# A change to a kernel

A Trainium2 kernel in raw Bass. Each change is traced through the code before it is run; then its result is given, and at the end why.

## The inputs

From the reference program:

~~~python
kernel_name = 'mk_flamingo_gated_d2_seqx_r8_6879a9'
~~~

The reference program's inputs, by name, type and shape:

~~~text
x: float32 [128, 64, 128]
ctx_1024: float32 [128, 64, 128]
mask_1x1xSxS2_ik0: int32 [1, 1, 64, 64]
mask_BxSxS2_ik1: int32 [128, 64, 64]
g_xattn: float32 [2]
g_ffn: float32 [2]
L0_xattn_wq_w: float32 [128, 128]
L0_xattn_wq_b: float32 [128]
L0_xattn_wk_w: float32 [128, 128]
L0_xattn_wk_b: float32 [128]
L0_xattn_wv_w: float32 [128, 128]
L0_xattn_wv_b: float32 [128]
L0_xattn_wo_w: float32 [128, 128]
L0_xattn_wo_b: float32 [128]
L0_ffn_Wr: float32 [128, 8]
L0_ffn_Wu: float32 [7, 128, 512]
L0_ffn_Wg: float32 [7, 128, 512]
L0_ffn_Wd: float32 [7, 512, 128]
L0_ffn_Wu_s: float32 [128, 512]
L0_ffn_Wg_s: float32 [128, 512]
L0_ffn_Wd_s: float32 [512, 128]
L1_ffn_Wg: float32 [128, 8]
L1_ffn_W1: float32 [8, 128, 512]
L1_ffn_b1: float32 [8, 512]
L1_ffn_W2: float32 [8, 512, 128]
L1_ffn_b2: float32 [8, 128]
~~~

## The kernel

This version passes the check below. Parts that the changes do not touch are left out, as marked.

~~~python
from contextlib import ExitStack
import numpy as np
import concourse.bass as bass
from concourse import mybir
F32 = mybir.dt.float32
I32 = mybir.dt.int32
ALU = mybir.AluOpType
ACT = mybir.ActivationFunctionType
AX = mybir.AxisListType
P = 128
SEQ = 64
BATCH = 128
D = 128
HEADS = 16
DK = D // HEADS
TOKENS = BATCH * SEQ
TILES = TOKENS // P
CHUNK = 4
CHUNKS = TILES // CHUNK
E = 8
F = 512
FB = F // P
# ... lines 23 to 25 left out
SLOTS = (TOKENS // P + E, 2 * TOKENS // P + E)
MAX_SLOTS = max(SLOTS)
C_IDENT, C_TRI, C_ONES = 0, P, 2 * P
C_HEAD = 3 * P
C_HALF = C_HEAD + 4
# ... lines 31 to 37 stand in the diff
    c[:, C_TRI:C_TRI + P] = np.triu(np.ones((P, P)), 1)
    c[:, C_ONES:C_ONES + P] = 1.0
    c[:, C_HEAD:C_HEAD + 4] = (np.arange(P)[:, None] % 32) // DK == np.arange(4)
    c[:, C_HALF:C_HALF + 2] = np.arange(P)[:, None] // (P // 2) == np.arange(2)
# ... lines 42 to 47 stand in the diff
    shape = list(ap.shape)
    shape[dim] = n
    return ap.broadcast_to(shape)
def pipeline(eng, tiles, unroll, stages, peeled=2):
    last = max(lag for lag, _ in stages)
# ... lines 53 to 65 left out
def reused(t, buffers):
    return not isinstance(t, int) or t >= buffers
def absorb(eng, ticks):
    eng.sem_inc(ticks, 1)
class Chain:
    def __init__(self, eng, sem):
        self.eng, self.sem, self.n = eng, sem, 0
    def __call__(self, instruction):
        self.n += 1
        instruction.then_inc(self.sem, 1)
        self.eng.wait_ge(self.sem, self.n)
# ... lines 77 to 80 left out
        counted = ctx.enter_context(nc.semaphore("inputs_counted"))
        block = ctx.enter_context(nc.Block())
        @block.sync
        def _(sp):
            n = 0
            xv = k.x_in.rearrange("(t p) d -> p t d", p=P)
            for a in range(0, TILES, TILES // 4):
                sp.dma_start(k.x[:, a:a + TILES // 4, :], xv[:, a:a + TILES // 4, :]).then_inc(arrived, 16)
                n += 1
            sp.dma_start(k.const[:], k.const_in).then_inc(arrived, 16)
            sp.dma_start(k.gates[:, 0:2], k.g_xattn.partition_broadcast(P)).then_inc(arrived, 16)
            sp.dma_start(k.gates[:, 2:4], k.g_ffn.partition_broadcast(P)).then_inc(arrived, 16)
            sp.wait_ge(arrived, 16 * (n + 3))
        @block.vector
        def _(dve):
            dve.wait_ge(arrived, 16 * 7)
            with dve.Fori(0, TILES // 16) as it:
                for i in range(16):
                    gather_stats(nc, k, 16 * it + i).then_inc(counted, 1)
            dve.wait_ge(counted, TILES)
        @block.scalar
        def _(act):
            act.wait_ge(arrived, 16 * 7)
            nc.scalar.activation(k.gates[:], k.gates[:], ACT.Tanh).then_inc(ready, 1)
def gather_stats(nc, k, t):
    return nc.vector.bn_stats(k.stats[:, bass.ds(t, 1), :].rearrange("p a s -> p (a s)"),
                              k.x[:, bass.ds(t, 1), :].rearrange("p a s -> p (a s)"))
def layer_stats(nc, k, name):
    with ExitStack() as ctx:
        def sb(n, shape):
            return ctx.enter_context(nc.sbuf_tensor(f"{name}_{n}", shape, F32))
        stats = k.stats
        a, b, c, v = (sb(n, [P, TILES]) for n in ("a", "b", "c", "v"))
        steps = ctx.enter_context(nc.semaphore(f"{name}_steps"))
        var_ready = ctx.enter_context(nc.semaphore(f"{name}_var_ready"))
        root_ready = ctx.enter_context(nc.semaphore(f"{name}_root_ready"))
        block = ctx.enter_context(nc.Block())
# ... lines 118 to 135 left out
        def _(act):
            act.wait_ge(var_ready, 1)
            nc.scalar.activation(a[:], v[:], ACT.Sqrt).then_inc(root_ready, 1)
def normalize(nc, k, out, t):
    return nc.vector.tensor_scalar(out, k.x[:, bass.ds(t, 1), :].rearrange("p a d -> p (a d)"),
                                   k.mean[:, bass.ds(t, 1)], k.rstd[:, bass.ds(t, 1)],
                                   ALU.subtract, ALU.mult)
def project(nc, k, layer):
    first = layer == 0
    with ExitStack() as ctx:
        def sb(n, shape, dt=F32):
            return ctx.enter_context(nc.sbuf_tensor(f"pj{layer}_{n}", shape, dt))
        def ps(n):
            return ctx.enter_context(nc.psum_tensor(f"pj{layer}_{n}", [P, 512], F32))
        def sem(n):
            return ctx.enter_context(nc.semaphore(f"pj{layer}_{n}"))
        xn = [sb(f"xn{i}", [P, CHUNK, D]) for i in range(2)]
        xt = [sb(f"xt{i}", [P, CHUNK * P]) for i in range(2)]
# ... lines 154 to 166 left out
        setup = sem("setup")
        steps = sem("steps")
# ... lines 169 to 171 left out
        normed, transposed, xt_ready = sem("normed"), sem("transposed"), sem("xt_ready")
        q_done, k_done, v_done = sem("q_done"), sem("k_done"), sem("v_done")
        q_ready, k_ready, v_ready = sem("q_ready"), sem("k_ready"), sem("v_ready")
        stored = [sem(f"stored{i}") for i in range(2)]
        outs = 3 if first else 1
        block = ctx.enter_context(nc.Block())
# ... lines 178 to 188 left out
            def load(it, par):
                c = 2 * it + par
                if reused(c, 2):
                    sp.wait_ge(v_done, c - 1)
                sp.dma_start(ctxt[par][:], k.ctxt_in[:, bass.ts(c, 512)]).then_inc(ctx_in[par], 16)
            def store(it, par):
                c = 2 * it + par
                sp.wait_ge(q_ready, c + 1)
                sp.dma_start(k.qt[:, bass.ts(c, 512)], q_sb[par][:]).then_inc(stored[par], 16)
                if first:
                    sp.wait_ge(k_ready, c + 1)
                    sp.dma_start(k.kt[:, bass.ts(c, 512)], k_sb[par][:]).then_inc(stored[par], 16)
                    sp.wait_ge(v_ready, c + 1)
                    sp.dma_start(k.v.rearrange("(t p) d -> p t d", p=P)[:, bass.ts(c, CHUNK), :],
                                 v_sb[par][:]).then_inc(stored[par], 16)
# ... lines 204 to 220 left out
            def norm(it, par):
                c = 2 * it + par
                if reused(c, 2):
                    dve.wait_ge(transposed, c - 1)
                for j in range(CHUNK):
                    normalize(nc, k, xn[par][:, j, :], c * CHUNK + j).then_inc(normed, 1)
# ... lines 227 to 305 left out
def attend(nc, k, layer):
    first = layer == 0
    HALF = P // 2
    LOAD = 4
    U = 2 * LOAD
    with ExitStack() as ctx:
        def sb(n, shape, dt=F32):
            return ctx.enter_context(nc.sbuf_tensor(f"at{layer}_{n}", shape, dt))
        def ps(n, shape):
            return ctx.enter_context(nc.psum_tensor(f"at{layer}_{n}", shape, F32))
        def sem(n):
            return ctx.enter_context(nc.semaphore(f"at{layer}_{n}"))
# ... lines 318 to 326 left out
        heads = [sb(f"heads{i}", [P, D]) for i in range(4)]
        ps_s = [ps(f"ps_s{i}", [P, 2, 512]) for i in range(2)]
        ps_p = ps("ps_p", [P, 8, P])
# ... lines 330 to 336 stand in the diff
        sums_sb = [sb(f"sums{i}", [P, HEADS, DK + 1]) for i in range(4)]
        loaded = [sem(f"loaded{i}") for i in range(2)]
# ... lines 339 to 345 stand in the diff
        inverted, normalized, sums_out = sem("inverted"), sem("normalized"), sem("sums_out")
        heads_turned, ht_ready, projected, added = (
            sem("heads_turned"), sem("ht_ready"), sem("projected"), sem("added"))
        block = ctx.enter_context(nc.Block())
# ... lines 350 to 353 left out
        def _(sp):
# ... lines 355 to 360 left out
            def load(it, par):
# ... lines 362 to 370 left out
                for G in range(2):
                    for b in range(2):
                        rows = slice(HALF * G + 32 * b, HALF * G + 32 * b + 32)
# ... lines 374 to 378 left out
                for G in range(2):
                    for b in range(2):
                        rows = slice(HALF * G + 32 * b, HALF * G + 32 * b + 32)
                        for g in range(2):
                            sp.dma_start(q2[par][rows, G, g, :, b * SEQ:(b + 1) * SEQ],
                                         qv[G, b, :, g, some, :]).then_inc(loaded[par], 16)
# ... lines 385 to 391 stand in the diff
            for i in range(2):
                for r in range(2):
                    nc.gpsimd.memset(vals[i][HALF * r:HALF * r + HALF, :, :, :, r, DK:DK + 1],
                                     1.0).then_inc(cleared, 1)
            pool.wait_ge(cleared, 6)
            head_of = k.const[:, C_HEAD:C_HEAD + 4]
            def spread_keys(it, buf):
# ... lines 399 to 403 left out
                for G in range(SPREADS):
                    rows = slice(HALF * G, HALF * G + HALF) if first else slice(0, P)
# ... lines 406 to 435 left out
        def _(pe):
# ... lines 437 to 461 left out
            def weigh(it, kk):
# ... lines 463 to 468 left out
                for u in range(8):
                    last = nc.tensor.matmul(ps_o[:, 36 * u:36 * u + 36], pt[par][:, u, :],
# ... lines 471 to 479 left out
            def project_heads(it, kk):
                t = U * it + kk
                if not reused(t, 1):
                    pe.wait_ge(setup, 16)
                pe.wait_ge(ht_ready, t + 1)
                nc.tensor.matmul(ps_w[:, P:2 * P], ht[:], wo[:], start=True, stop=True).then_inc(projected, 1)
            pipeline(pe, TILES, U, [(0, scores)] + ([(5, turn_heads)] if first else []) + [(2, turn), (3, weigh)]
# ... lines 487 to 497 stand in the diff
                nc.scalar.activation(s_sb[buf][:], s_sb[buf][:], ACT.Exp).then_inc(exped, 1)
            def turn_out(it, kk):
                t, par = U * it + kk, kk % 2
                act.wait_ge(turned, t + 1)
                if reused(t, 2):
                    act.wait_ge(summed, t - 1)
# ... lines 504 to 506 left out
            def sums_away(it, kk):
# ... lines 508 to 511 left out
                for b in range(2):
                    rows = slice(HALF * b, HALF * b + HALF)
                    nc.scalar.activation(sums_sb[buf][rows, :, :].rearrange("p (u r) c -> p u r c", r=2),
                                         sums[rows, :, b, :, :], ACT.Copy).then_inc(sums_out, 1)
            def heads_out(it, kk):
                t = U * it + kk
                act.wait_ge(heads_turned, t + 1)
# ... lines 519 to 525 stand in the diff
            def soften(it, kk):
                t, par, s = U * it + kk, kk % 2, s_sb[kk % 4]
# ... lines 528 to 569 left out
            if first:
                ident = k.const[:, C_IDENT:C_IDENT + P]
                dve.wait_ge(marked, 2)
                for i in range(2):
                    for G in range(2):
                        rows = slice(HALF * (1 - G), HALF * (1 - G) + HALF)
                        nc.vector.tensor_copy(q2[i][rows, G, :, :, :].rearrange("p g t (b q) -> p (g t b) q", b=2),
                                              spread(ident[rows, rows], 1, 4 * LOAD)).then_inc(marked, 1)
                        nc.vector.tensor_copy(keys[i][rows, G, :, :, :, :].rearrange("p h g t k -> p (h g t) k"),
                                              spread(k.bias0[rows, :], 1, 8 * LOAD)).then_inc(marked, 1)
            if first:
                pipeline(dve, TILES, U, [(6, add), (0, soften), (4, divide), (7, count)], peeled=1)
# ... lines 582 to 587 stand in the diff
    with ExitStack() as ctx:
        def sb(n, shape, dt=F32):
            return ctx.enter_context(nc.sbuf_tensor(f"ro{layer}_{n}", shape, dt))
        def ps(n):
            return ctx.enter_context(nc.psum_tensor(f"ro{layer}_{n}", [P, 512], F32))
        def sem(n):
            return ctx.enter_context(nc.semaphore(f"ro{layer}_{n}"))
        xn = [sb(f"xn{i}", [P, CHUNK, D]) for i in range(2)]
        xt = [sb(f"xt{i}", [P, CHUNK * P]) for i in range(2)]
# ... lines 597 to 600 left out
        work, prob = sb("work", [P, TILES, E]), sb("prob", [P, TILES, E])
        hot = [sb(f"hot{i}", [P, TILES, E]) for i in range(picks)]
        before = [sb(f"before{i}", [P, TILES, E]) for i in range(picks)]
        total = sb("total", [P, picks, E])
        m = [sb(f"m{i}", [P, TILES]) for i in range(picks)]
# ... lines 606 to 614 stand in the diff
        block = ctx.enter_context(nc.Block())
# ... lines 616 to 621 stand in the diff
            def transposes(it, par):
                c = 2 * it + par
                pe.wait_ge(normed, CHUNK * (c + 1))
                if reused(c, 2):
                    pe.wait_ge(xt_ready, c - 1)
                for j in range(CHUNK):
                    last = nc.tensor.transpose(ps_t[par][:, j * P:(j + 1) * P], xn[par][:, j, :], ident)
# ... lines 629 to 648 left out
        def _(act):
            def columns(it, par):
                c = 2 * it + par
                act.wait_ge(transposed, c + 1)
                if reused(c, 2):
                    act.wait_ge(logits_done, c - 1)
                    if not layer:
                        act.wait_ge(copied, c - 1)
                nc.scalar.activation(xt[par][:], ps_t[par][:], ACT.Copy).then_inc(xt_ready, 1)
            pipeline(act, CHUNKS, 2, [(0, columns)])
            act.wait_ge(diff_ready, 1)
            nc.scalar.activation(prob[:], work[:], ACT.Exp).then_inc(prob_ready, 1)
        @block.vector
        def _(dve):
            def norm(it, par):
# ... lines 664 to 669 stand in the diff
                c = 2 * it + par
                dve.wait_ge(xt_ready, c + 1)
                nc.vector.tensor_scalar(k.xnt[:, bass.ts(c, 512)], xt[par][:], 1.0, None,
                                        ALU.mult).then_inc(copied, 1)
# ... lines 674 to 739 left out
            do(nc.vector.tensor_scalar(n_tiles[:], n_tiles[:], float(P), None, ALU.mult))
            do(nc.vector.tensor_tensor_scan(ends[:], k.const[:, C_ONES:C_ONES + E], n_tiles[:], 0.0,
                                            ALU.mult, ALU.add))
            do(nc.vector.tensor_tensor(starts[:], ends[:], n_tiles[:], ALU.subtract))
# ... lines 744 to 810 stand in the diff
                if reused(w, 8):
                    dve.wait_ge(summed, 2 * it + kk // 4 - 1)
                nc.vector.tensor_tensor(hid[kk][:], act_g[par][:], ps_u[par][:], ALU.mult).then_inc(multiplied, 1)
            def add(it, kk):
                if kk % CHUNK != CHUNK - 1:
# ... lines 816 to 853 stand in the diff
                    w, par = U * it + kk, kk % 2
                    act.wait_ge(projected, w + 1)
                    if reused(w, 2):
                        act.wait_ge(multiplied, w - 1)
                    nc.scalar.activation(act_g[par][:], ps_g[par][:], ACT.Silu).then_inc(gated, 1)
                pipeline(act, TILES, U, [(0, gate)])
def experts(nc, k, layer):
    slots = SLOTS[layer]
    swiglu = layer == 0
    with ExitStack() as ctx:
        def sb(n, shape, dt=F32):
            return ctx.enter_context(nc.sbuf_tensor(f"ex{layer}_{n}", shape, dt))
        def ps(n):
# ... lines 867 to 935 stand in the diff
                s, par = U * it + kk, kk % 2
                pe.wait_ge(rows_in[kk], 16 * (it + 1))
                if reused(s, 1):
                    pe.wait_ge(xt_ready, s)
                nc.tensor.transpose(ps_x[:, 0:P], xs[kk][:], ident).then_inc(x_turned, 1)
            def project_in(it, kk):
# ... lines 942 to 950 left out
            def turn_h(it, kk):
# ... lines 952 to 955 left out
                for c in range(FB):
                    last = nc.tensor.transpose(ps_h[par][:, c * P:(c + 1) * P], hid[par][:, c * P:(c + 1) * P], ident)
                last.then_inc(h_turned, 1)
            def project_out(it, kk):
# ... lines 960 to 962 left out
                if reused(s, 1):
                    pe.wait_ge(y_ready, s)
                for c in range(FB):
                    last = nc.tensor.matmul(ps_y[:, 0:D], ht[par][:, c, :],
# ... lines 967 to 973 stand in the diff
                s, par = U * it + kk, kk % 2
                act.wait_ge(x_turned, s + 1)
                if reused(s, 2):
                    act.wait_ge(projected, s - 1)
                nc.scalar.activation(xt[par][:], ps_x[:, 0:P], ACT.Copy).then_inc(xt_ready, 1)
            def gate(it, kk):
# ... lines 980 to 983 left out
                nc.scalar.activation(act_g[par][:], ps_g[par][:], ACT.Silu).then_inc(gated, 1)
            def h_out(it, kk):
                s, par = U * it + kk, kk % 2
                act.wait_ge(h_turned, s + 1)
                if reused(s, 2):
# ... lines 989 to 999 stand in the diff
                    dve.wait_ge(gated, s + 1)
                else:
                    e = expert_of(dve, s)
                    dve.wait_ge(projected, s + 1)
# ... lines 1004 to 1006 left out
                nc.vector.tensor_tensor(hid[par][:], ps_u[par][:], other,
                                        ALU.mult if swiglu else ALU.add).then_inc(hid_ready, 1)
            def output(it, kk):
                s, par = U * it + kk, kk % 2
# ... lines 1011 to 1081 stand in the diff
        def _(pool):
            pool.sem_clear(numbers)
class Tensors:
    pass
def build(nc, tensors):
    k = tensors
# ... lines 1088 to 1095 stand in the diff
        k.x = sb("x", [P, TILES, D])
        k.const = sb("const", [P, C_ALL])
        k.gates = sb("gates", [P, 4])
# ... lines 1099 to 1105 stand in the diff
        for layer in range(2):
            if layer:
                clear_semaphores(nc, numbers)
            with ExitStack() as own:
# ... lines 1110 to 1112 left out
                else:
                    k.mask1 = own.enter_context(nc.sbuf_tensor("mask1", [P, TILES, SEQ], I32))
                    k.bias1 = own.enter_context(nc.sbuf_tensor("bias1", [P, TILES, SEQ], F32))
                layer_stats(nc, k, f"lnq{layer}")
# ... lines 1117 to 1128 stand in the diff
    from concourse.bass_utils import run_bass_kernel_spmd
    a = {n: np.asarray(v) for n, v in inputs.items()}
    ctx = a["ctx_1024"].reshape(TOKENS, D)
    given = {
# ... lines 1133 to 1161 left out
    given = {n: np.ascontiguousarray(v) for n, v in given.items()}
# ... lines 1163 to 1171 left out
~~~

## The check

Each version is built for the chip and then run in the instruction-level simulator with its race detector on. The run must end, and the outputs must be finite and agree with the reference within bounds. A version can fail by a data race, a semaphore race, a deadlock, NaN or inf, wrong values, a read of memory that it has not written, or a refusal by the build. The simulator fills memory that was never written with NaN and refuses most reads of bytes that still belong to an earlier tile. The race detector takes semaphore waits and drains, with what follows from them, as order. Queue order serves between TensorE's matmuls and transposes, except in the row-tile case below; on another engine it does not order a compute instruction's write after an earlier compute instruction's read, whatever the distance. It also counts as data races, when nothing orders them, two engines on one PSUM bank and 32-partition quadrant, reads included; two matmuls from different row tiles of one tiling mode into one bank and quadrant; and two Pool instructions in which different Q7 cores both read or both write the same 16 partitions, the cores being counted from each operand's start partition. A wait on an engine's compute instruction covers its earlier compute instructions. Most reads of SBUF or PSUM bytes last written under another tensor's name are refused, padding included.

## Change 1, to the kernel above

~~~diff
--- before.py
+++ after.py
@@ -31,7 +31,9 @@
 C_FIRST = C_HALF + 2
 C_EXPERT = C_FIRST + E
 C_SLOT = C_EXPERT + E
-C_ALL = C_SLOT + MAX_SLOTS
+C_LANE = C_SLOT + MAX_SLOTS
+C_TOKEN = C_LANE + P
+C_ALL = C_TOKEN + TILES
 def constants():
     c = np.zeros((P, C_ALL), np.float32)
     c[:, C_IDENT:C_IDENT + P] = np.eye(P)
@@ -42,6 +44,8 @@
     c[:, C_FIRST:C_FIRST + E] = E - np.arange(E)
     c[:, C_EXPERT:C_EXPERT + E] = np.arange(E)
     c[:, C_SLOT:C_SLOT + MAX_SLOTS] = P * np.arange(MAX_SLOTS)
+    c[:, C_LANE:C_LANE + P] = np.arange(P)
+    c[:, C_TOKEN:C_TOKEN + TILES] = 1 + np.arange(P)[:, None] + P * np.arange(TILES)
     return c
 def spread(ap, dim, n):
     ap = ap.unsqueeze(dim)
@@ -330,7 +334,6 @@
         ps_o = ps("ps_o", [P, 512])
         ps_w = ps("ps_w", [P, 512])
         sums = ps_o[:, 0:8 * 36].rearrange("p (u b r c) -> p u b r c", b=2, r=2, c=DK + 1)
-        zeros = sb("zeros", [P, 8 * D])
         if first:
             wo = sb("wo", [P, D])
             ht = sb("ht", [P, P])
@@ -339,7 +342,6 @@
         setup, cleared = sem("setup"), sem("cleared")
         sp_ticks, pool_ticks, dve_ticks = sem("sp_ticks"), sem("pool_ticks"), sem("dve_ticks")
         marked, counted = sem("marked"), sem("counted")
-        zeros_ready, filled = sem("zeros_ready"), sem("filled")
         keys_spread, vals_spread = sem("keys_spread"), sem("vals_spread")
         scored, masked, topped, shifted = sem("scored"), sem("masked"), sem("topped"), sem("shifted")
         exped, turned, turned_out, summed = sem("exped"), sem("turned"), sem("turned_out"), sem("summed")
@@ -385,7 +387,6 @@
             pipeline(sp, TILES // LOAD, 2, [(0, load)])
         @block.gpsimd
         def _(pool):
-            nc.gpsimd.memset(zeros[:], 0.0).then_inc(zeros_ready, 1)
             for i in range(2):
                 nc.gpsimd.memset(vals[i][:], 0.0).then_inc(cleared, 1)
             pool.wait_ge(cleared, 2)
@@ -487,11 +488,6 @@
                      + ([(5, project_heads)] if first else []), peeled=1)
         @block.scalar
         def _(act):
-            act.wait_ge(zeros_ready, 1)
-            fills = SLOTS[layer] // 8
-            for i in range(fills):
-                act.dma_start(k.xs[layer][8 * P * i:8 * P * (i + 1), :].rearrange("(p r) d -> p (r d)", p=P),
-                              zeros[:]).then_inc(filled, 16)
             def exponent(it, kk):
                 t, buf = U * it + kk, kk % 4
                 act.wait_ge(shifted, t + 1)
@@ -519,7 +515,6 @@
                 nc.scalar.activation(ht[:], ps_w[:, 0:P], ACT.Copy).then_inc(ht_ready, 1)
             pipeline(act, TILES, U, ([(5, heads_out)] if first else []) + [(4, sums_away), (2, turn_out), (0, exponent)],
                      peeled=1)
-            act.wait_ge(filled, 16 * fills)
         @block.vector
         def _(dve):
             gate = k.gates[:, layer:layer + 1]
@@ -582,6 +577,19 @@
             else:
                 pipeline(dve, TILES, U, [(5, add), (0, soften), (4, divide), (6, count)], peeled=1)
             dve.wait_ge(counted, TILES)
+def load_experts(sp, k, layer):
+    given = E - 1 if layer == 0 else E
+    w1, wd = (k.up, k.down) if layer == 0 else (k.w1, k.w2)
+    sp.dma_start(k.w_in[:, 0:given * F].rearrange("p (e f) -> p e f", e=given),
+                 w1.rearrange("e p f -> p e f")).then_inc(k.weights_in, 16)
+    if layer == 0:
+        sp.dma_start(k.w_gate[:, 0:given * F].rearrange("p (e f) -> p e f", e=given),
+                     k.gate.rearrange("e p f -> p e f")).then_inc(k.weights_in, 16)
+    else:
+        sp.dma_start(k.b1_all[:], k.b1.rearrange("e f -> (e f)").partition_broadcast(P)).then_inc(k.weights_in, 16)
+        sp.dma_start(k.b2_all[:], k.b2.rearrange("e d -> (e d)").partition_broadcast(P)).then_inc(k.weights_in, 16)
+    sp.dma_start(k.w_out[:, 0:given * FB * D].rearrange("p (e c d) -> p e c d", e=given, c=FB),
+                 wd.rearrange("e (c p) d -> p e c d", p=P)).then_inc(k.weights_in, 16)
 def route(nc, k, layer):
     picks = layer + 1
     slots = SLOTS[layer]
@@ -606,9 +614,10 @@
         col, inv_sum = sb("col", [P, TILES]), sb("inv_sum", [P, TILES])
         tiles_i, n_tiles = sb("tiles_i", [P, E], I32), sb("n_tiles", [P, E])
         ends, starts = sb("ends", [P, E]), sb("starts", [P, E])
-        load_e = sb("load_e", [P, E])
+        load_e, slot_i = sb("load_e", [P, E]), sb("slot_i", [P, TILES], I32)
         ge_end, row = sb("ge_end", [P, slots, E]), sb("row", [P, slots])
         setup, normed, transposed, xt_ready = sem("setup"), sem("normed"), sem("transposed"), sem("xt_ready")
+        kept = [sem(f"kept{i}") for i in range(2)]
         copied, logits_done, logits_out = sem("copied"), sem("logits_done"), sem("logits_out")
         steps, hot_ready, counted = sem("steps"), sem("hot_ready"), sem("counted")
         diff_ready, prob_ready = sem("diff_ready"), sem("prob_ready")
@@ -616,6 +625,15 @@
         @block.sync
         def _(sp):
             sp.dma_start(router[:], k.routers[layer]).then_inc(setup, 16)
+            def keep_rows(it, par):
+                c = 2 * it + par
+                sp.wait_ge(normed, CHUNK * (c + 1))
+                sp.dma_start(k.xn.rearrange("(t p) d -> p t d", p=P)[:, bass.ts(c, CHUNK), :],
+                             xn[par][:]).then_inc(kept[par], 16)
+            pipeline(sp, CHUNKS, 2, [(0, keep_rows)])
+            load_experts(sp, k, layer)
+            for par in range(2):
+                sp.wait_ge(kept[par], 16 * CHUNKS // 2)
         @block.tensor
         def _(pe):
             ident = k.const[:, C_IDENT:C_IDENT + P]
@@ -664,6 +682,7 @@
                 c = 2 * it + par
                 if reused(c, 2):
                     dve.wait_ge(transposed, c - 1)
+                    dve.wait_ge(kept[par], 16 * it)
                 for j in range(CHUNK):
                     normalize(nc, k, xn[par][:, j, :], c * CHUNK + j).then_inc(normed, 1)
             def keep_columns(it, par):
@@ -744,67 +763,68 @@
             do(nc.vector.tensor_tensor(before[0][:], before[0][:], spread(starts[:], 1, TILES), ALU.add))
             for i in range(picks):
                 chosen(col[:], i, before[0][:])
-                do(nc.vector.tensor_copy(k.dest[i][:], col[:]))
+                do(nc.vector.tensor_copy(slot_i[:], col[:]))
+                do(nc.vector.tensor_scalar(slot_i[:], slot_i[:], 7, None, ALU.arith_shift_right))
+                do(nc.vector.tensor_copy(k.tile_at[i][:], slot_i[:]))
+                do(nc.vector.tensor_scalar(k.tile_at[i][:], k.tile_at[i][:], float(P), None, ALU.mult))
+                do(nc.vector.tensor_tensor(k.lane[i][:], col[:], k.tile_at[i][:], ALU.subtract))
             do(nc.vector.tensor_tensor(ge_end[:], spread(k.const[:, C_SLOT:C_SLOT + slots], 2, E),
                                        spread(ends[:], 1, slots), ALU.is_ge))
             do(nc.vector.tensor_reduce(row[:], ge_end[:], AX.X, ALU.add))
             do(nc.vector.tensor_scalar(row[:], row[:], E - 1.0, None, ALU.min))
             do(nc.vector.tensor_copy(k.slot_expert[:, 0:slots], row[:]))
-def dispatch(nc, k, layer):
+def place(nc, k, layer):
     picks = layer + 1
+    slots = SLOTS[layer]
     shared = layer == 0
     with ExitStack() as ctx:
         def sb(n, shape, dt=F32):
-            return ctx.enter_context(nc.sbuf_tensor(f"di{layer}_{n}", shape, dt))
+            return ctx.enter_context(nc.sbuf_tensor(f"pl{layer}_{n}", shape, dt))
         def ps(n):
-            return ctx.enter_context(nc.psum_tensor(f"di{layer}_{n}", [P, 512], F32))
+            return ctx.enter_context(nc.psum_tensor(f"pl{layer}_{n}", [P, 512], F32))
         def sem(n):
-            return ctx.enter_context(nc.semaphore(f"di{layer}_{n}"))
+            return ctx.enter_context(nc.semaphore(f"pl{layer}_{n}"))
         U = 8
-        xn = [sb(f"xn{i}", [P, D]) for i in range(2)]
-        to = [[sb(f"to{i}_{j}", [P, 1], I32) for i in range(2)] for j in range(picks)]
+        in_lane = [[sb(f"in_lane{i}_{j}", [P, P]) for i in range(2)] for j in range(picks)]
+        in_tile = [[sb(f"in_tile{i}_{j}", [P, slots]) for i in range(2)] for j in range(picks)]
+        number = [k.const[:, C_TOKEN:C_TOKEN + TILES]]
+        if not shared:
+            later = sb("later", [P, TILES])
+            number.append(later[:])
+        holds, empty, over = sb("holds", [P, slots]), sb("empty", [P, slots]), sb("over", [P, slots])
+        spare = sb("spare", [P, 1])
+        ps_m = ps("ps_m")
         if shared:
             wu, wg, wd = sb("wu", [P, F]), sb("wg", [P, F]), sb("wd", [P, FB, D])
             act_g = [sb(f"act_g{i}", [P, 512]) for i in range(2)]
             hid = [sb(f"hid{i}", [P, 512]) for i in range(8)]
             ps_u, ps_g, ps_y = ([ps(f"ps_{n}{i}") for i in range(2)] for n in "ugy")
-        setup, ticks = sem("setup"), sem("ticks")
-        normed, indexed = sem("normed"), sem("indexed")
-        scattered = [sem(f"scattered{i}") for i in range(2)]
+        setup, steps = sem("setup"), sem("steps")
+        marked, placed = sem("marked"), sem("placed")
         projected, gated, multiplied, summed, added = (
             sem("projected"), sem("gated"), sem("multiplied"), sem("summed"), sem("added"))
         block = ctx.enter_context(nc.Block())
-        @block.sync
-        def _(sp):
-            if shared:
+        if shared:
+            @block.sync
+            def _(sp):
                 sp.dma_start(wu[:], k.shared_up).then_inc(setup, 16)
                 sp.dma_start(wg[:], k.shared_gate).then_inc(setup, 16)
                 sp.dma_start(wd[:], k.shared_down.rearrange("(c p) d -> p c d", p=P)).then_inc(setup, 16)
-        @block.gpsimd
-        def _(pool):
-            def scatter(it, kk):
-                t, par = U * it + kk, kk % 2
-                n = U // 2 * it + kk // 2
-                if reused(t, 2):
-                    pool.wait_ge(scattered[par], 16 * picks * n)
-                for i in range(picks):
-                    nc.gpsimd.tensor_copy(to[i][par][:], k.dest[i][:, bass.ds(t, 1)]).then_inc(indexed, 1)
-                pool.wait_ge(indexed, picks * (t + 1))
-                pool.wait_ge(normed, t + 1)
-                absorb(pool, ticks)
-                for i in range(picks):
-                    nc.gpsimd.indirect_dma_start(k.xs[layer], bass.IndirectOffsetOnAxis(ap=to[i][par][:, 0:1], axis=0),
-                                                 xn[par][:], None).then_inc(scattered[par], 16)
-            pipeline(pool, TILES, U, [(0, scatter)])
-            for par in range(2):
-                pool.wait_ge(scattered[par], 16 * picks * TILES // 2)
         @block.vector
         def _(dve):
-            def norm(it, kk):
+            do = Chain(dve, steps)
+            if not shared:
+                do(nc.vector.tensor_scalar(later[:], number[0], float(TOKENS), None, ALU.add))
+            def mark(it, kk):
                 t, par = U * it + kk, kk % 2
                 if reused(t, 2):
-                    dve.wait_ge(scattered[par], 16 * picks * (U // 2 * it + kk // 2))
-                normalize(nc, k, xn[par][:], t).then_inc(normed, 1)
+                    dve.wait_ge(placed, t - 1)
+                for i in range(picks):
+                    nc.vector.tensor_scalar(in_lane[i][par][:], k.const[:, C_LANE:C_LANE + P],
+                                            k.lane[i][:, bass.ds(t, 1)], None, ALU.is_equal).then_inc(marked, 1)
+                    nc.vector.tensor_scalar(in_tile[i][par][:], k.const[:, C_SLOT:C_SLOT + slots],
+                                            k.tile_at[i][:, bass.ds(t, 1)], number[i][:, bass.ds(t, 1)],
+                                            ALU.is_equal, ALU.mult).then_inc(marked, 1)
             def multiply(it, kk):
                 w, par = U * it + kk, kk % 2
                 dve.wait_ge(gated, w + 1)
@@ -816,38 +836,54 @@
                     return
                 c = 2 * it + kk // CHUNK
                 dve.wait_ge(summed, c + 1)
-                dve.wait_ge(normed, CHUNK * (c + 1))
                 xc = k.x[:, bass.ts(c, CHUNK), :]
                 nc.vector.scalar_tensor_tensor(xc, ps_y[kk // CHUNK][:].rearrange("p (t d) -> p t d", d=D),
                                                k.gates[:, 2:3], xc, ALU.mult, ALU.add).then_inc(added, 1)
-            pipeline(dve, TILES, U, [(0, norm)] + ([(0, multiply), (4, add)] if shared else []))
+            pipeline(dve, TILES, U, [(0, mark)] + ([(0, multiply), (4, add)] if shared else []))
+            dve.wait_ge(placed, TILES)
+            do(nc.vector.tensor_copy(holds[:], ps_m[:, 0:slots]))
+            do(nc.vector.tensor_scalar(spare[:], number[0][:, 0:1], float(picks * TOKENS), None, ALU.add))
+            do(nc.vector.tensor_scalar(empty[:], holds[:], 0.0, spare[:, 0:1], ALU.is_equal, ALU.mult))
+            do(nc.vector.tensor_tensor(empty[:], empty[:], holds[:], ALU.add))
+            do(nc.vector.tensor_scalar(k.slot_rows[:, 0:slots, 1], empty[:], -1.0, None, ALU.add))
+            do(nc.vector.tensor_scalar(over[:], holds[:], TOKENS + 0.5, -float(TOKENS), ALU.is_ge, ALU.mult))
+            do(nc.vector.tensor_scalar(holds[:], holds[:], -1.0, 0.0, ALU.add, ALU.max))
+            do(nc.vector.tensor_tensor(k.slot_rows[:, 0:slots, 0], holds[:], over[:], ALU.add))
+        @block.tensor
+        def _(pe):
+            def fill(it, kk):
+                t, par = U * it + kk, kk % 2
+                pe.wait_ge(marked, 2 * picks * (t + 1))
+                for i in range(picks):
+                    last = nc.tensor.matmul(ps_m[:, 0:slots], in_lane[i][par][:], in_tile[i][par][:],
+                                            start=not reused(t, 1) and i == 0,
+                                            stop=isinstance(t, int) and t == TILES - 1 and i == picks - 1)
+                last.then_inc(placed, 1)
+            def project_up(it, kk):
+                w, par, f = U * it + kk, kk % 2, kk % FB
+                if not reused(w, 1):
+                    pe.wait_ge(setup, 16 * 3)
+                if reused(w, 2):
+                    pe.wait_ge(multiplied, w - 1)
+                cols = k.xnt[:, bass.ts(2 * it + kk // CHUNK, 512)]
+                nc.tensor.matmul(ps_g[par][:], wg[:, f * P:(f + 1) * P], cols, start=True, stop=True)
+                nc.tensor.matmul(ps_u[par][:], wu[:, f * P:(f + 1) * P], cols,
+                                 start=True, stop=True).then_inc(projected, 1)
+            def project_down(it, kk):
+                if kk % CHUNK != CHUNK - 1:
+                    return
+                c, par = 2 * it + kk // CHUNK, kk // CHUNK
+                pe.wait_ge(multiplied, CHUNK * (c + 1))
+                if reused(c, 2):
+                    pe.wait_ge(added, c - 1)
+                for j in range(CHUNK):
+                    for f in range(FB):
+                        last = nc.tensor.matmul(ps_y[par][:, j * P:(j + 1) * P],
+                                                hid[4 * par + f][:, j * P:(j + 1) * P], wd[:, f, :],
+                                                start=f == 0, stop=f == FB - 1)
+                last.then_inc(summed, 1)
+            pipeline(pe, TILES, U, [(1, fill)] + ([(0, project_up), (2, project_down)] if shared else []))
         if shared:
-            @block.tensor
-            def _(pe):
-                def project_up(it, kk):
-                    w, par, f = U * it + kk, kk % 2, kk % FB
-                    if not reused(w, 1):
-                        pe.wait_ge(setup, 16 * 3)
-                    if reused(w, 2):
-                        pe.wait_ge(multiplied, w - 1)
-                    cols = k.xnt[:, bass.ts(2 * it + kk // CHUNK, 512)]
-                    nc.tensor.matmul(ps_g[par][:], wg[:, f * P:(f + 1) * P], cols, start=True, stop=True)
-                    nc.tensor.matmul(ps_u[par][:], wu[:, f * P:(f + 1) * P], cols,
-                                     start=True, stop=True).then_inc(projected, 1)
-                def project_down(it, kk):
-                    if kk % CHUNK != CHUNK - 1:
-                        return
-                    c, par = 2 * it + kk // CHUNK, kk // CHUNK
-                    pe.wait_ge(multiplied, CHUNK * (c + 1))
-                    if reused(c, 2):
-                        pe.wait_ge(added, c - 1)
-                    for j in range(CHUNK):
-                        for f in range(FB):
-                            last = nc.tensor.matmul(ps_y[par][:, j * P:(j + 1) * P],
-                                                    hid[4 * par + f][:, j * P:(j + 1) * P], wd[:, f, :],
-                                                    start=f == 0, stop=f == FB - 1)
-                    last.then_inc(summed, 1)
-                pipeline(pe, TILES, U, [(0, project_up), (2, project_down)])
             @block.scalar
             def _(act):
                 def gate(it, kk):
@@ -867,69 +903,61 @@
             return ctx.enter_context(nc.psum_tensor(f"ex{layer}_{n}", [P, 512], F32))
         def sem(n):
             return ctx.enter_context(nc.semaphore(f"ex{layer}_{n}"))
-        U = 4
-        w_in = sb("w_in", [P, E * F])
-        w_out = sb("w_out", [P, E * FB * D])
+        U = 8
+        w_in, w_out = k.w_in, k.w_out
         if swiglu:
-            w_gate = sb("w_gate", [P, E * F])
+            w_gate = k.w_gate
             act_g = [sb(f"act_g{i}", [P, F]) for i in range(2)]
         else:
-            b1, b2 = sb("b1", [P, E * F]), sb("b2", [P, E * D])
-        xs = [sb(f"xs{i}", [P, D]) for i in range(4)]
+            b1, b2 = k.b1_all, k.b2_all
+        rows = [sb(f"rows{i}", [P, 2], I32) for i in range(U)]
+        xs = [sb(f"xs{i}", [P, D]) for i in range(U)]
         xt = [sb(f"xt{i}", [P, P]) for i in range(2)]
         hid = [sb(f"hid{i}", [P, F]) for i in range(2)]
         ht = [sb(f"ht{i}", [P, FB, P]) for i in range(2)]
-        y = [sb(f"y{i}", [P, D]) for i in range(2)]
+        y = [sb(f"y{i}", [P, D]) for i in range(U)]
         ps_x, ps_y = ps("ps_x"), ps("ps_y")
         ps_u, ps_h = [ps(f"ps_u{i}") for i in range(2)], [ps(f"ps_h{i}") for i in range(2)]
         ps_g = [ps(f"ps_g{i}") for i in range(2)] if swiglu else None
-        setup, cleared = sem("setup"), sem("cleared")
-        rows_in = [sem(f"rows_in{i}") for i in range(4)]
+        cleared, indexed, ticks = sem("cleared"), sem("indexed"), sem("ticks")
+        rows_in = [sem(f"rows_in{i}") for i in range(U)]
         x_turned, xt_ready, projected, gated = sem("x_turned"), sem("xt_ready"), sem("projected"), sem("gated")
         hid_ready, h_turned, ht_ready, summed, y_ready = (
             sem("hid_ready"), sem("h_turned"), sem("ht_ready"), sem("summed"), sem("y_ready"))
-        stored = [sem(f"stored{i}") for i in range(2)]
+        stored = [sem(f"stored{i}") for i in range(U)]
         given = E - 1 if swiglu else E
         loads = 3 if swiglu else 4
         block = ctx.enter_context(nc.Block())
         def expert_of(eng, s):
             return eng.value_load(k.slot_expert[0:1, bass.ds(s, 1)], min_val=0, max_val=E - 1)
-        @block.sync
-        def _(sp):
-            w1, wd = (k.up, k.down) if swiglu else (k.w1, k.w2)
-            sp.dma_start(w_in[:, 0:given * F].rearrange("p (e f) -> p e f", e=given),
-                         w1.rearrange("e p f -> p e f")).then_inc(setup, 16)
-            if swiglu:
-                sp.dma_start(w_gate[:, 0:given * F].rearrange("p (e f) -> p e f", e=given),
-                             k.gate.rearrange("e p f -> p e f")).then_inc(setup, 16)
-            else:
-                sp.dma_start(b1[:], k.b1.rearrange("e f -> (e f)").partition_broadcast(P)).then_inc(setup, 16)
-                sp.dma_start(b2[:], k.b2.rearrange("e d -> (e d)").partition_broadcast(P)).then_inc(setup, 16)
-            sp.dma_start(w_out[:, 0:given * FB * D].rearrange("p (e c d) -> p e c d", e=given, c=FB),
-                         wd.rearrange("e (c p) d -> p e c d", p=P)).then_inc(setup, 16)
-            def load(it, kk):
-                s = U * it + kk
-                if reused(s, 4):
-                    sp.wait_ge(x_turned, s - 3)
-                sp.dma_start(xs[kk][:], k.xs[layer][bass.ts(s, P), :]).then_inc(rows_in[kk], 16)
-            pipeline(sp, slots, U, [(0, load)])
         @block.gpsimd
         def _(pool):
             if swiglu:
                 nc.gpsimd.memset(w_in[:, given * F:], 0.0).then_inc(cleared, 1)
                 nc.gpsimd.memset(w_gate[:, given * F:], 0.0).then_inc(cleared, 1)
                 nc.gpsimd.memset(w_out[:, given * FB * D:], 0.0).then_inc(cleared, 1)
-            def store(it, kk):
-                s, par = U * it + kk, kk % 2
+            def gather(it, kk):
+                s = U * it + kk
+                pool.wait_ge(indexed, s + 1)
+                if reused(s, U):
+                    pool.wait_ge(x_turned, s - U + 1)
+                absorb(pool, ticks)
+                nc.gpsimd.indirect_dma_start(xs[kk][:], None, k.xn,
+                                             bass.IndirectOffsetOnAxis(ap=rows[kk][:, 0:1], axis=0)
+                                             ).then_inc(rows_in[kk], 16)
+            def scatter(it, kk):
+                s = U * it + kk
                 pool.wait_ge(y_ready, s + 1)
-                pool.dma_start(k.ys[layer][bass.ts(s, P), :], y[par][:]).then_inc(stored[par], 16)
-            pipeline(pool, slots, U, [(0, store)])
-            for par in range(2):
-                pool.wait_ge(stored[par], 16 * slots // 2)
+                absorb(pool, ticks)
+                nc.gpsimd.indirect_dma_start(k.ys[layer], bass.IndirectOffsetOnAxis(ap=rows[kk][:, 1:2], axis=0),
+                                             y[kk][:], None).then_inc(stored[kk], 16)
+            pipeline(pool, slots, U, [(0, gather), (5, scatter)], peeled=1)
+            for kk in range(U):
+                pool.wait_ge(stored[kk], 16 * slots // U)
         @block.tensor
         def _(pe):
             ident = k.const[:, C_IDENT:C_IDENT + P]
-            pe.wait_ge(setup, 16 * loads)
+            pe.wait_ge(k.weights_in, 16 * loads)
             if swiglu:
                 pe.wait_ge(cleared, 3)
             def turn_x(it, kk):
@@ -967,7 +995,7 @@
                                             w_out[:, bass.ds(e * (FB * D) + c * D, D)],
                                             start=c == 0, stop=c == FB - 1)
                 last.then_inc(summed, 1)
-            pipeline(pe, slots, U, [(0, turn_x), (1, project_in), (2, turn_h), (3, project_out)])
+            pipeline(pe, slots, U, [(0, turn_x), (2, turn_h), (1, project_in), (3, project_out)], peeled=1)
         @block.scalar
         def _(act):
             def x_out(it, kk):
@@ -989,11 +1017,18 @@
                     act.wait_ge(summed, s - 1)
                 nc.scalar.activation(ht[par][:].rearrange("p c t -> p (c t)"), ps_h[par][:],
                                      ACT.Copy if swiglu else ACT.Gelu).then_inc(ht_ready, 1)
-            pipeline(act, slots, U, [(0, x_out)] + ([(1, gate)] if swiglu else []) + [(2, h_out)])
+            pipeline(act, slots, U, [(0, x_out), (2, h_out)] + ([(1, gate)] if swiglu else []), peeled=1)
         @block.vector
         def _(dve):
             if not swiglu:
-                dve.wait_ge(setup, 16 * loads)
+                dve.wait_ge(k.weights_in, 16 * loads)
+            def index(it, kk):
+                s = U * it + kk
+                if reused(s, U):
+                    dve.wait_ge(rows_in[kk], 16 * it)
+                    dve.wait_ge(stored[kk], 16 * it)
+                nc.vector.tensor_scalar(rows[kk][:], k.slot_rows[:, bass.ds(s, 1), :].rearrange("p a c -> p (a c)"),
+                                        1.0, None, ALU.mult).then_inc(indexed, 1)
             def hidden(it, kk):
                 s, par = U * it + kk, kk % 2
                 if swiglu:
@@ -1011,71 +1046,67 @@
                 if not swiglu:
                     e = expert_of(dve, s)
                 dve.wait_ge(summed, s + 1)
-                if reused(s, 2):
-                    dve.wait_ge(stored[par], 16 * (2 * it + kk // 2))
+                if reused(s, U):
+                    dve.wait_ge(stored[kk], 16 * it)
                 if swiglu:
-                    nc.vector.tensor_copy(y[par][:], ps_y[:, 0:D]).then_inc(y_ready, 1)
+                    nc.vector.tensor_copy(y[kk][:], ps_y[:, 0:D]).then_inc(y_ready, 1)
                 else:
-                    nc.vector.tensor_tensor(y[par][:], ps_y[:, 0:D], b2[:, bass.ts(e, D)],
+                    nc.vector.tensor_tensor(y[kk][:], ps_y[:, 0:D], b2[:, bass.ts(e, D)],
                                             ALU.add).then_inc(y_ready, 1)
-            pipeline(dve, slots, U, [(1, hidden), (3, output)])
+            pipeline(dve, slots, U, [(0, index), (3, hidden), (5, output)], peeled=1)
 def combine(nc, k, layer):
     picks = layer + 1
     with ExitStack() as ctx:
         def sem(n):
             return ctx.enter_context(nc.semaphore(f"co{layer}_{n}"))
         U = 4
-        rows = [[ctx.enter_context(nc.sbuf_tensor(f"co{layer}_rows{i}_{j}", [P, D], F32)) for i in range(U)]
+        rows = [[ctx.enter_context(nc.sbuf_tensor(f"co{layer}_rows{i}_{j}", [P, CHUNK, D], F32)) for i in range(U)]
                 for j in range(picks)]
-        at = [[ctx.enter_context(nc.sbuf_tensor(f"co{layer}_at{i}_{j}", [P, 1], I32)) for i in range(U)]
-              for j in range(picks)]
-        indexed, added, stored, ticks = sem("indexed"), sem("added"), sem("stored"), sem("ticks")
+        added, stored = sem("added"), sem("stored")
         counted, dve_ticks = sem("counted"), sem("dve_ticks")
-        gathered = [sem(f"gathered{i}") for i in range(U)]
+        loaded = [sem(f"loaded{i}") for i in range(U)]
         block = ctx.enter_context(nc.Block())
-        @block.gpsimd
-        def _(pool):
-            def gather(it, kk):
-                t = U * it + kk
-                if reused(t, U):
-                    pool.wait_ge(added, picks * (t - U + 1))
+        @block.sync
+        def _(sp):
+            def load(it, kk):
+                c = U * it + kk
+                if reused(c, U):
+                    sp.wait_ge(added, picks * CHUNK * (c - U + 1))
                 for i in range(picks):
-                    nc.gpsimd.tensor_copy(at[i][kk][:], k.dest[i][:, bass.ds(t, 1)]).then_inc(indexed, 1)
-                pool.wait_ge(indexed, picks * (t + 1))
-                absorb(pool, ticks)
-                for i in range(picks):
-                    nc.gpsimd.indirect_dma_start(rows[i][kk][:], None, k.ys[layer],
-                                                 bass.IndirectOffsetOnAxis(ap=at[i][kk][:, 0:1], axis=0)
-                                                 ).then_inc(gathered[kk], 16)
-            pipeline(pool, TILES, U, [(0, gather)])
+                    yv = k.ys[layer][i * TOKENS:(i + 1) * TOKENS, :].rearrange("(t p) d -> p t d", p=P)
+                    sp.dma_start(rows[i][kk][:], yv[:, bass.ts(c, CHUNK), :]).then_inc(loaded[kk], 16)
+            pipeline(sp, CHUNKS, U, [(0, load)], peeled=1)
         @block.vector
         def _(dve):
             def add(it, kk):
-                t = U * it + kk
-                xt = k.x[:, bass.ds(t, 1), :].rearrange("p a d -> p (a d)")
-                dve.wait_ge(gathered[kk], 16 * picks * (it + 1))
+                c = U * it + kk
+                dve.wait_ge(loaded[kk], 16 * picks * (it + 1))
                 for i in range(picks):
                     if i:
-                        dve.wait_ge(added, picks * t + i)
-                    nc.vector.scalar_tensor_tensor(xt, rows[i][kk][:], k.weight[i][:, bass.ds(t, 1)], xt,
-                                                   ALU.mult, ALU.add).then_inc(added, 1)
+                        dve.wait_ge(added, picks * CHUNK * c + CHUNK)
+                    for j in range(CHUNK):
+                        t = CHUNK * c + j
+                        xt = k.x[:, bass.ds(t, 1), :].rearrange("p a d -> p (a d)")
+                        nc.vector.scalar_tensor_tensor(xt, rows[i][kk][:, j, :], k.weight[i][:, bass.ds(t, 1)], xt,
+                                                       ALU.mult, ALU.add).then_inc(added, 1)
                 if not layer:
-                    dve.wait_ge(added, picks * (t + 1))
+                    dve.wait_ge(added, CHUNK * (c + 1))
                     absorb(dve, dve_ticks)
-                    gather_stats(nc, k, t).then_inc(counted, 1)
-            pipeline(dve, TILES, U, [(0, add)])
+                    for j in range(CHUNK):
+                        gather_stats(nc, k, CHUNK * c + j).then_inc(counted, 1)
+            pipeline(dve, CHUNKS, U, [(0, add)], peeled=1)
             if not layer:
                 dve.wait_ge(counted, TILES)
         if layer:
-            @block.sync
-            def _(sp):
+            @block.scalar
+            def _(act):
                 ov = k.out.rearrange("(t p) d -> p t d", p=P)
-                def store(it, par):
-                    c = 2 * it + par
-                    sp.wait_ge(added, picks * CHUNK * (c + 1))
-                    sp.dma_start(ov[:, bass.ts(c, CHUNK), :], k.x[:, bass.ts(c, CHUNK), :]).then_inc(stored, 16)
-                pipeline(sp, CHUNKS, 2, [(0, store)])
-                sp.wait_ge(stored, 16 * CHUNKS)
+                def store(it, kk):
+                    c = U * it + kk
+                    act.wait_ge(added, picks * CHUNK * (c + 1))
+                    act.dma_start(ov[:, bass.ts(c, CHUNK), :], k.x[:, bass.ts(c, CHUNK), :]).then_inc(stored, 16)
+                pipeline(act, CHUNKS, U, [(0, store)], peeled=1)
+                act.wait_ge(stored, 16 * CHUNKS)
 def clear_semaphores(nc, numbers):
     with nc.Block() as block:
         @block.gpsimd
@@ -1088,8 +1119,8 @@
     k.qt = nc.dram_tensor("qt", (D, TOKENS), F32).ap()
     k.kt = nc.dram_tensor("kt", (D, TOKENS), F32).ap()
     k.v = nc.dram_tensor("v", (TOKENS, D), F32).ap()
-    k.xs = [nc.dram_tensor(f"slot_x{i}", (SLOTS[i] * P, D), F32).ap() for i in range(2)]
-    k.ys = [nc.dram_tensor(f"slot_y{i}", (SLOTS[i] * P, D), F32).ap() for i in range(2)]
+    k.xn = nc.dram_tensor("xn", (TOKENS, D), F32).ap()
+    k.ys = [nc.dram_tensor(f"ys{i}", ((i + 1) * TOKENS + P, D), F32).ap() for i in range(2)]
     with ExitStack() as ctx:
         def sb(n, shape, dt=F32):
             return ctx.enter_context(nc.sbuf_tensor(n, shape, dt))
@@ -1099,7 +1130,9 @@
         k.stats = sb("stats", [P, TILES, 6])
         k.mean, k.rstd = sb("mean", [P, TILES]), sb("rstd", [P, TILES])
         k.weight = [sb(f"weight{i}", [P, TILES]) for i in range(2)]
-        k.dest = [sb(f"dest{i}", [P, TILES], I32) for i in range(2)]
+        k.tile_at = [sb(f"tile_at{i}", [P, TILES]) for i in range(2)]
+        k.lane = [sb(f"lane{i}", [P, TILES]) for i in range(2)]
+        k.slot_rows = sb("slot_rows", [P, MAX_SLOTS, 2])
         k.slot_expert = sb("slot_expert", [P, MAX_SLOTS], I32)
         numbers = range(min(nc.free_semaphores), max(nc.free_semaphores) + 1)
         load_inputs(nc, k)
@@ -1117,12 +1150,21 @@
                 project(nc, k, layer)
                 attend(nc, k, layer)
             with ExitStack() as own:
-                layer_stats(nc, k, f"lnf{layer}")
+                def weights(n, shape):
+                    return own.enter_context(nc.sbuf_tensor(f"{n}{layer}", shape, F32))
+                k.w_in, k.w_out = weights("w_in", [P, E * F]), weights("w_out", [P, E * FB * D])
                 if layer == 0:
-                    k.xnt = own.enter_context(nc.sbuf_tensor("xnt", [P, TOKENS], F32))
-                route(nc, k, layer)
-                dispatch(nc, k, layer)
-            experts(nc, k, layer)
+                    k.w_gate = weights("w_gate", [P, E * F])
+                else:
+                    k.b1_all, k.b2_all = weights("b1_all", [P, E * F]), weights("b2_all", [P, E * D])
+                k.weights_in = own.enter_context(nc.semaphore(f"weights_in{layer}"))
+                with ExitStack() as shared:
+                    layer_stats(nc, k, f"lnf{layer}")
+                    if layer == 0:
+                        k.xnt = shared.enter_context(nc.sbuf_tensor("xnt", [P, TOKENS], F32))
+                    route(nc, k, layer)
+                    place(nc, k, layer)
+                experts(nc, k, layer)
             combine(nc, k, layer)
 def kernel(**inputs):
     import concourse.bacc as bacc
~~~

### Trace

1. Hunks, in order.
- Constants: C_LANE (0..127) and C_TOKEN (1+p+128t); C_ALL becomes 734 columns.
- attend: `zeros`, `zeros_ready`, `filled` and the `k.xs` fills go.
- `load_experts`: weights DMAs on `k.weights_in`.
- route: `slot_i`, `kept[2]`, sync stores of `xn` into DRAM `k.xn`; `tile_at` and `lane` replace `dest`.
- `dispatch` becomes `place`: `in_lane`, `in_tile`, `ps_m`, `slot_rows`; its Pool scatter goes.
- experts: U=8, `rows`, `xs`, `y` by eight, Pool gather and scatter, PE/ACT stage order, peeled=1.
- combine: plain loads of [P, CHUNK, D] rows; stores move to ACT.
- build: `k.xn`, resized `k.ys`, weights allocated outside route.

2. Space. Layer 0 in route holds x 32 KiB, weights 48 KiB, xnt 32 KiB, const 2.9 KiB and a few tens of KiB of temporaries, far under 208 KiB. `place` uses `ps_m` plus six banks, seven of eight. experts keeps x, y, u×2, h×2, g×2: eight. `ps_m` has at most 136 fp32 columns, inside one bank.

3. Are the removed fills missed? They initialised `k.xs`, which nothing reads now. `act.wait_ge(filled, ...)` and `zeros_ready` leave together with their increments.

4. `keep_rows` against `norm`. Chunk 0 waits normed≥4 and raises kept[0] to 16. Chunk 2 (it=1) on DVE waits transposed≥1 and `kept[par], 16 * it` = 16. Chunk 15 waits kept[1]≥112, seven earlier stores. Sync ends on 16*16//2=128 for each parity, so `k.xn` is landed before experts gathers it. The next increment of kept[par] needs a later normed, which DVE issues after its wait, so no partial sum can stand in.

5. Weights. Layer 0 issues 3 DMAs, layer 1 issues 4; PE waits `16 * loads` = 48 or 64, and DVE waits 64 in layer 1 for the biases. Only the full total is waited on. The tail for expert 7 is written by the Pool memsets into bytes disjoint from the DMAs, and PE waits cleared≥3. The tensors live in `own`, outside route and experts, so the name stays the same.

6. Slot arithmetic. For col=300: slot_i=300, shifted by 7 gives 2, tile_at=256, lane=44. Every step goes through `do`, which waits. The shift's input and output are both int32 and the values are small.

7. Matmul in `place`. `out[lane, slot]` = sum over p of in_lane[p, lane]·in_tile[p, slot]; one token owns each place, so the sum is its number. `start` holds only at t=0, i=0; lag 1 with two peeled trips keeps t=0 a Python int. Every later matmul accumulates, and the first clears the bits of the bank on all four quadrants. The last `stop` has no hardware effect by the Trainium skill's PSUM page.

8. `mark` against `fill`. mark(2) waits placed≥1, fill(0). fill(0) waits marked≥2·picks; fill(63) waits 128·picks. DVE step w needs fill(w-2) from PE step w-1, and PE step w needs mark(w-1), so no cycle forms. The wait on `normed` dropped from `add` protected `k.x` reads by `normalize`; `mark` does not read `k.x`.

9. Decoding. An empty place gives spare = 1+p+picks·8192, minus 1: dump row picks·8192+p, within the picks·8192+128 rows. A held number n gives output row n-1; `over` subtracts 8192 for second picks, so input rows lie in 0..8191. `over` is read from `holds` before `holds` is rewritten. Empty places gather row 0, which is finite and written.

10. experts reuse. gather(8) waits indexed≥9 and x_turned≥1. index(8) waits rows_in[0]≥16 and stored[0]≥16, so both DMAs reading rows[0] have ended. output(8) waits stored[0]≥16 before writing y[0]. In the first loop trip a lagged s of 3..7 waits stored≥0, harmless. Finally stored[kk] reaches 16·9 or 16·17, for 72 or 136 slots.

11. Deadlock through the new order? PE step s runs turn_x(s), turn_h(s-2), project_in(s-1), project_out(s-3). turn_h(s-2) needs hidden(s-2), in DVE step s+1, behind index(s+1), which needs scatter(s-7) in Pool step s-2. That needs output(s-7) in DVE step s-2. hidden(s-2) needs gate(s-2), ACT step s-1, fed by project_in(s-2) in PE step s-1. ACT step s waits turn_h(s-2) before gate(s-1), matching PE's order. Of the edges traced here, only the one to DVE step s+1 runs forward, and its own needs are met earlier. No cycle.

12. Do scatters overlap in DRAM? Real rows are unique over all slots. Dump rows are not: layer 0 uses at most 71 of 72 tiles, so the last tile is empty, and it writes rows 8192..8319, which partly filled tiles also write. Scatters s and s+1 are held apart only by `y_ready`; `stored[kk]` orders s with s+8. The Trainium skill's DMA page says that DMAs through one engine are not ordered in their writes, so two dump-row writes are physically unordered. Nothing reads those rows: combine slices only `i * TOKENS:(i + 1) * TOKENS`. Within one DMA the indices are unique, since the spare row depends on p. Whether the detector resolves indirect rows is not visible; the passing kernel kept several indirect scatters into one DRAM tensor in flight, so a whole-tensor overlap is evidently not counted. This remains the real doubt.

13. combine. Chunk c=4 waits added≥picks·4·1, the adds of chunk 0. With two picks, chunk 0 waits added≥4 before the second pass, and chunk 15 waits ≥124. The ACT store waits 8(c+1). Layer 0 statistics wait 4(c+1). loaded[kk] counts 16·picks per trip, and its next load needs the adds. All token rows of `k.ys` were scattered, and Pool waited for them.

14. Weighing: the values, counts and order hold in the traced places. The riskiest access is the scatter to shared dump rows; no line orders neighbours, though combine's slice keeps those bytes out of every result. Real rows are closed by the final `pool.wait_ge(stored[kk], 16 * slots // U)`. The forecast is a pass, with a DRAM write-write race as the main alternative.

Verdict before the run: it passes the check (chance of passing: 60 in 100).

### Result

The version failed with a data race.

~~~text
RaceCondition: Single-core race (core 0)
WRITE(ys0) without proper synchronization with prior op WRITE(ys0) that updates ex0_stored1 to 144, but this WRITE only waited on ex0_stored1 >= 128. Both are SDMA packets (numbered per (queue, engine) ring, over the whole run, in the order their producers registered them): prior is packet #136 on SWDGE queue 0 (qPoolDynamic) engine 9; current is packet #138 on SWDGE queue 0 (qPoolDynamic) engine 9: same ring (engine 9), but no packet from #136 up to (not including) #138 carries DMB or WB, and a bit on the later packet itself orders nothing before it. Remedy: DMB or WB on the earlier packet (o [cut]
Prior Instruction I-3951 :  PL DMACopy out=[dt.float32@ys0_set:[[128, 8320], [1, 128]]] in=[dt.float32@ex0_y1_set:[[128, 128], [1, 128]], dt.int32@ex0_rows1_set+1:[[2, 128], [1, 1]], R[Pool_last_index_3949]] queue=qPoolDynamic mode=Copy oob_is_err=True cce_op=AluOpType.bypass single_packet=False ant_dge_precooked=False  update:S[ex0_stored1]+=16
Current Instruction I-3964 :  PL DMACopy out=[dt.float32@ys0_set:[[128, 8320], [1, 128]]] in=[dt.float32@ex0_y2_set:[[128, 128], [1, 128]], dt.int32@ex0_rows2_set+1:[[2, 128], [1, 1]], R[Pool_last_index_3962]] queue=qPoolDynamic mode=Copy oob_is_err=True cce_op=AluOpType.bypass single_packet=False ant_dge_precooked=False  update:S[ex0_stored2]+=16
~~~

## Why change 1 failed

Another version passed the same check. Against the failing version:

~~~diff
--- before.py
+++ after.py
@@ -792,7 +792,7 @@
             later = sb("later", [P, TILES])
             number.append(later[:])
         holds, empty, over = sb("holds", [P, slots]), sb("empty", [P, slots]), sb("over", [P, slots])
-        spare = sb("spare", [P, 1])
+        spare = sb("spare", [P, slots])
         ps_m = ps("ps_m")
         if shared:
             wu, wg, wd = sb("wu", [P, F]), sb("wg", [P, F]), sb("wd", [P, FB, D])
@@ -842,8 +842,9 @@
             pipeline(dve, TILES, U, [(0, mark)] + ([(0, multiply), (4, add)] if shared else []))
             dve.wait_ge(placed, TILES)
             do(nc.vector.tensor_copy(holds[:], ps_m[:, 0:slots]))
-            do(nc.vector.tensor_scalar(spare[:], number[0][:, 0:1], float(picks * TOKENS), None, ALU.add))
-            do(nc.vector.tensor_scalar(empty[:], holds[:], 0.0, spare[:, 0:1], ALU.is_equal, ALU.mult))
+            do(nc.vector.tensor_scalar(spare[:], k.const[:, C_SLOT:C_SLOT + slots], number[0][:, 0:1],
+                                       float(picks * TOKENS), ALU.add, ALU.add))
+            do(nc.vector.scalar_tensor_tensor(empty[:], holds[:], 0.0, spare[:], ALU.is_equal, ALU.mult))
             do(nc.vector.tensor_tensor(empty[:], empty[:], holds[:], ALU.add))
             do(nc.vector.tensor_scalar(k.slot_rows[:, 0:slots, 1], empty[:], -1.0, None, ALU.add))
             do(nc.vector.tensor_scalar(over[:], holds[:], TOKENS + 0.5, -float(TOKENS), ALU.is_ge, ALU.mult))
@@ -1120,7 +1121,7 @@
     k.kt = nc.dram_tensor("kt", (D, TOKENS), F32).ap()
     k.v = nc.dram_tensor("v", (TOKENS, D), F32).ap()
     k.xn = nc.dram_tensor("xn", (TOKENS, D), F32).ap()
-    k.ys = [nc.dram_tensor(f"ys{i}", ((i + 1) * TOKENS + P, D), F32).ap() for i in range(2)]
+    k.ys = [nc.dram_tensor(f"ys{i}", ((i + 1) * TOKENS + SLOTS[i] * P, D), F32).ap() for i in range(2)]
     with ExitStack() as ctx:
         def sb(n, shape, dt=F32):
             return ctx.enter_context(nc.sbuf_tensor(n, shape, dt))
~~~

The message names two indirect scatters into `ys0`. The first brings `ex0_stored1` to 144 = 16·9, so it is slot 65. The second updates `ex0_stored2` and is likely slot 66. The failing code sets `spare` to 1+p+picks·TOKENS, whatever the slot, so lane p's empty place in every slot goes to row 8192+p. Two slots with the same lane empty write one row.

`scatter` waits only for `y_ready`. Of that semaphore, the slot 66 scatter knew only `ex0_stored1` >= 128, which is its eight earlier scatters, up to slot 57. Which lanes clashed is not printed. Likely both slots lie at or past the last tokens.

The rule is in the message: one ring does not order two packets' writes of the same bytes without DMB or WB. The DMA page agrees: an earlier descriptor need not have finished writing when a later one completes, and only a completion semaphore orders them.

The repair adds `k.const[:, C_SLOT:C_SLOT + slots]` to `spare`, applies it with `scalar_tensor_tensor`, and enlarges the dump area of `k.ys` from `P` to `SLOTS[i] * P` rows. Each place then owns a row, 8192+128·slot+p in layer 0. That removes the overlap rather than hiding it.

Only the checker objects: `combine` loads `i * TOKENS:(i + 1) * TOKENS`, so no result reads the disputed rows. A chip run of the failing version: not run.

The trace in hindsight. Step 12 found this kind of write pair, neighbouring scatters to shared dump rows, and then let it go: "Whether the detector resolves indirect rows is not visible". It argued that whole-tensor overlap is not counted. That acquits only disjoint rows; the dump rows are truly shared, so under either reading they overlap. The check counts unordered accesses to the same memory, with no exception for bytes that nobody reads.

Its account of the order was true but incomplete. `stored[kk]` holds s against s+8, and in addition `scatter(s)` follows `gather(s+5)`, whose `indexed` wait carries `index(s+5)`'s wait on the scatter of s-3. In the steady loop only distances 1 and 2 are open.

The collision was certain in layer 0. At most 71 of 72 slots are used, so slot 71 is all empty. If 71 are used, 896 places are empty over eight tails of at most 127 each, so slot 70 has at least 7 empty. Otherwise slot 70 is empty too. Step 14 called this an alternative.

To carry over. When padding lanes of successive indirect scatters are sent to a dump area, check that two scatters in flight never name the same dump row. Dead bytes keep the result right but do not exempt the writes from the race check.
